# Transformer layer with cosine attention, causal attention and four gated experts

A Trainium2 kernel in raw Bass, and a series of changes to it. Each change is traced through the code, then its result is given.

The kernel normalises the input, projects it, and splits cosine and rotary queries and keys into bf16 parts that are transposed through two PSUM banks called `aux`. A loop of `ITERS` = 8 trips then handles one batch and one group of four heads per trip: `pe` computes scores into two alternating PSUM slots, `act` writes their exponentials to `probs`, and `pe` sums values in `acc`. `dve` empties the `aux` banks and `acc`, `sp` lays out the transposed parts by DMA, and `pool` pads the values. Later loops over `CHUNKS` = 4 apply the output projection, the gate and the experts. Every engine runs its own stream, and semaphores order them; many semaphores start with a credit that `dve` adds.

## The inputs

The reference program's inputs, by name, type and shape:

~~~text
L0_attn_x: float32 [2, 1024, 128]
L0_attn_Wq: float32 [128, 128]
L0_attn_Wk: float32 [128, 128]
L0_attn_Wv: float32 [128, 128]
L0_attn_g_scale: float32 []
L0_ffn_g1: float32 [128]
L0_ffn_g2: float32 [128]
L0_ffn_wq: float32 [128, 128]
L0_ffn_wk: float32 [128, 32]
L0_ffn_wv: float32 [128, 32]
L0_ffn_wo: float32 [128, 128]
L0_ffn_gate: float32 [128, 4]
L0_ffn_w1: float32 [4, 128, 384]
L0_ffn_w2: float32 [4, 384, 128]
L0_ffn_w3: float32 [4, 128, 384]
~~~

## The kernel

This version passes the check below. Parts that the changes do not touch are left out, as marked.

~~~python
from contextlib import ExitStack
import concourse.bass as bass
from concourse import mybir
F32 = mybir.dt.float32
BF16 = mybir.dt.bfloat16
ALU = mybir.AluOpType
ACT = mybir.ActivationFunctionType
AX = mybir.AxisListType
ds = bass.ds
P = 128
BATCH, SEQ, DIM = 2, 1024, 128
TILES = BATCH * SEQ // P
SEQ_TILES = SEQ // P
CT = 4
CHUNKS = TILES // CT
CHUNK = CT * P
HEADS, KV_HEADS, HD = 16, 4, 8
GROUP = 4
GROUPS = HEADS // GROUP
ITERS = BATCH * GROUPS
PARTS = 4
HEAD_COLS = PARTS * HD
WINDOW = 3 * HD
TERMS = 3 * WINDOW
Q_WINDOWS, K_WINDOWS = (0, 0, HD), (0, HD, 0)
QK_HEADS = 2 * HEADS
ROPE_HEADS = HEADS + KV_HEADS
QK_COLS, ROPE_COLS, V_COLS = 2 * DIM, ROPE_HEADS * HD, DIM + KV_HEADS * HD
EXPERTS, HIDDEN = 4, 384
HT = HIDDEN // P
LN_EPS, RMS_EPS, NORM_EPS = 1e-5, 1.1920928955078125e-07, 1e-12
MASKED = -1e30
BIG = 3e38
BANK = 512
SLOT = 2 * BANK
COS_STEPS = [(j, h, 1) for j in range(SEQ_TILES) for h in range(GROUP)]
CAUSAL_STEPS = ([(j, h, 1) for j in range(4) for h in range(GROUP)]
                + [(j, h, 2) for j in (4, 5) for h in (0, 2)] + [(6, 0, 4), (7, 0, 4)])
STEPS = len(COS_STEPS) + len(CAUSAL_STEPS)
MAX_PIECES = [(t, p) for t in range(SEQ_TILES) for p in range(1 + t // 4)]
COS_JOBS = ([("key", 0, 0), ("query", 0, 0), ("out_causal", 0, 0), ("out_causal", 1, 0)]
            + [("max", h, n) for h in (0, 1) for n in range(len(MAX_PIECES))] + [("neg_max", 0, 0)]
            + [("max", h, n) for h in (2, 3) for n in range(len(MAX_PIECES))] + [("neg_max", 1, 0)])
CAUSAL_JOBS = [("cos", 0, 0), ("cos", 1, 0), ("out_cos", 0, 0), ("out_cos", 1, 0)]
COS_ISSUED = [2, 2, 2, 4] + [min(4 + 2 * (i + 1), len(COS_JOBS) - 1) for i in range(26)] + [len(COS_JOBS)] * 2
CAUSAL_ISSUED = [2] * 7 + [3, 3] + [4] * (len(CAUSAL_STEPS) - 9)
JOBS = len(COS_JOBS) + len(CAUSAL_JOBS)
FIRST_JOBS = 2
assert STEPS % 2 == 0 and JOBS % 2 == 0 and FIRST_JOBS % 2 == 0
TILE_CREDIT = 2 * SEQ_TILES
RES_CREDIT = 3
LAID = {"q_cos": 48 * GROUP, "k_cos": 48 * GROUP, "query": 48 * GROUP, "key": 48, "neg_max": 32}
def build(nc, x, wq_cos, wk_cos, wv_cos, g_scale, g1, g2, wq, wk, wv, wo, gate, w1, w2, w3,
          cos_table, sin_table, out):
    ctx = ExitStack()
    with ctx:
        def sb(name, shape, dt=F32):
            return ctx.enter_context(nc.sbuf_tensor(name, shape, dt))
        def sem(name):
            return ctx.enter_context(nc.semaphore(name))
# ... lines 61 to 72 left out
        ident = sb("ident", [P, P])
        ident_b = sb("ident_b", [P, P], BF16)
        mask_q = sb("mask_q", [P, P], BF16)
        mask_k = sb("mask_k", [P, P], BF16)
        stat = sb("stat", [P, TILES, 6])
        s_mean, s_diff, s_var = sb("s_mean", [P, TILES]), sb("s_diff", [P, TILES]), sb("s_var", [P, TILES])
        roots = sb("roots", [P, 2, TILES])
        scales = sb("scales", [P, 2, TILES])
        parts_cos = sb("parts_cos", [P, TILES * QK_HEADS * HEAD_COLS], BF16)
        parts_rope = sb("parts_rope", [P, TILES * ROPE_HEADS * HEAD_COLS + P - HEAD_COLS], BF16)
        v_cos = sb("v_cos", [P, TILES * DIM])
        v_causal = sb("v_causal", [P, TILES * KV_HEADS * HD])
        q_cos_t = sb("q_cos_t", [TERMS, GROUP, SEQ], BF16)
        k_cos_t = sb("k_cos_t", [TERMS, GROUP, SEQ], BF16)
        q_causal_t = sb("q_causal_t", [TERMS + 1, GROUP, SEQ], BF16)
        k_causal_t = sb("k_causal_t", [TERMS + 1, SEQ], BF16)
        parts_t = {n: sb(f"parts_t_{n}", [P, SEQ], BF16) for n in ("q_cos", "k_cos", "query", "key")}
        neg_max_t = sb("neg_max_t", [2 * SEQ_TILES, 2, P], BF16)
        v_cos_pad = sb("v_cos_pad", [P, SEQ_TILES, GROUP, 32])
        v_causal_pad = sb("v_causal_pad", [P, SEQ_TILES, 32])
        neg_piece = sb("neg_piece", [P, GROUP, SEQ_TILES, 2])
        neg_max = sb("neg_max", [P, GROUP, SEQ_TILES], BF16)
        out_t = sb("out_t", [P, 2, SEQ])
        recip = sb("recip", [P, 2, CT, GROUP])
        att_cos = sb("att_cos", [P, ITERS * SEQ_TILES * 32])
        att_causal = sb("att_causal", [P, (ITERS + 1) * SEQ_TILES * 32])
        probs = sb("probs", [P, 2, GROUP, SEQ])
        room = probs[:, :, :, :].rearrange("p a h s -> p (a h s)")
        def part(start, size):
            return room[:, start:start + size]
# ... lines 103 to 119 left out
        logits = sb("logits", [P, TILES, EXPERTS])
        g_exp, g_rank = sb("g_exp", [P, TILES, EXPERTS]), sb("g_rank", [P, TILES, EXPERTS])
        g_cmp = sb("g_cmp", [P, 6, TILES])
        comb = sb("comb", [P, TILES * EXPERTS])
        ps = ctx.enter_context(nc.psum_tensor("ps", [P, 8, BANK], F32))
        acc = ps[:, 4:6, :]
        aux = [ps[:, 6 + i, :] for i in range(2)]
        aux_b = [a.bitcast(BF16) for a in aux]
        def slot(n):
            return ps[:, 2 * (n % 2):2 * (n % 2) + 2, :].rearrange("p b n -> p (b n)")
        s_x = [sem(f"x_landed{i}") for i in range(CHUNKS)]
        s_wqkv, s_small, s_w_rest, s_rope_t = sem("wqkv_landed"), sem("small_landed"), sem("rest_landed"), sem("tables_landed")
        s_const, s_clear = sem("constants_made"), sem("buffers_cleared")
        s_wscaled = sem("weights_scaled")
        s_dve0, s_stats, s_root0 = sem("dve_steps_stats"), sem("stats_made"), sem("roots_made")
        s_xn, s_xn_saved = sem("xn_staged"), sem("xn_saved")
        s_xt_ps, s_xt, s_proj = sem("xt_in_psum"), sem("xt_ready"), sem("projected")
        s_sq, s_vc, s_nsq, s_nroot = sem("squares_ready"), sem("v_copied"), sem("norm_squares_ready"), sem("norms_ready")
        s_dve1, s_rin, s_rope = sem("dve_steps_proj"), sem("rope_input_ready"), sem("rope_steps")
        s_again = sem("high_parts_again")
        s_hi, s_mid, s_res, s_lo = sem("high_parts"), sem("middle_parts"), sem("residues"), sem("low_parts")
        s_sc, s_pr = sem("scores_ready"), sem("probs_ready")
        s_pv, s_accfree = sem("key_tiles_used"), sem("acc_copied")
        s_fill, s_free = sem("aux_filled"), sem("aux_read")
        s_negmax, s_norm = sem("neg_max_ready"), sem("recips_ready")
        s_laid = {n: sem(f"laid_{n}") for n in ("q_cos", "k_cos", "query", "key", "neg_max")}
        s_va, s_vb = sem("v_cos_padded"), sem("v_causal_padded")
        s_f1 = {n: sem("f1_" + n) for n in ("staged", "t_ps", "t", "wo", "x1", "sq", "ssq", "sum", "y")}
        s_f2 = {n: sem("f2_" + n) for n in ("ms", "root", "r2", "xs", "t_ps", "t_stage", "t", "gate", "logits", "dve", "exp", "comb")}
        s_f3 = {n: sem("f3_" + n) for n in ("up", "silu", "h", "y", "y_used", "stored")}
        block = ctx.enter_context(nc.Block())
        def step_view(n, j, heads, causal):
            s = slot(n)
            if not causal or j < 4:
                return s[:, (j * P if causal else 0):SEQ].unsqueeze(1)
            width = SEQ - j * P
            if heads == 2:
                return s.rearrange("p (h n) -> p h n", h=2)[:, :, 0:width]
            return s[:, 0:heads * width].rearrange("p (h n) -> p h n", h=heads)
        @block.sync
        def _(sp):
            for c in range(CHUNKS):
                b, t0 = divmod(c * CT, SEQ_TILES)
                src = x[b, t0 * P:(t0 + CT) * P, :].rearrange("(t p) d -> p t d", p=P)
                dst = x_tok[:, c * CHUNK:(c + 1) * CHUNK].rearrange("p (t d) -> p t d", t=CT)
                sp.dma_start(dst, src).then_inc(s_x[c], 16)
            sp.dma_start(w_1[:, :, :], w1.rearrange("e i h -> i e h")).then_inc(s_w_rest, 16)
            sp.dma_start(w_3[:, :, :], w3.rearrange("e i h -> i e h")).then_inc(s_w_rest, 16)
            sp.dma_start(w_2[:, :, :], w2.rearrange("e (h i) d -> i (e h) d", i=P)).then_inc(s_w_rest, 16)
            sp.dma_start(w_o[:, :], wo).then_inc(s_w_rest, 16)
            sp.dma_start(w_gate[:, :], gate).then_inc(s_w_rest, 16)
            def lay_out(name, dst, windows, heads):
                for w, row in enumerate(windows):
                    for h in range(heads):
                        to = dst[w * WINDOW:(w + 1) * WINDOW, h, :] if heads > 1 else dst[w * WINDOW:(w + 1) * WINDOW, :]
                        sp.dma_start(to, parts_t[name][h * HEAD_COLS + row:h * HEAD_COLS + row + WINDOW, :])\
                          .then_inc(s_laid[name], 16)
            def lay_out_cos(base):
                sp.wait_ge(s_free, base + 3)
                lay_out("q_cos", q_cos_t, Q_WINDOWS, GROUP)
                sp.wait_ge(s_free, base + 4)
                lay_out("k_cos", k_cos_t, K_WINDOWS, GROUP)
            lay_out_cos(0)
            with sp.Fori(0, ITERS) as it:
                base = it * JOBS + FIRST_JOBS
                sp.wait_ge(s_free, base + 3)
                lay_out("key", k_causal_t, K_WINDOWS, 1)
                sp.wait_ge(s_free, base + 4)
                lay_out("query", q_causal_t, Q_WINDOWS, GROUP)
                for a in range(2):
                    sp.wait_ge(s_free, base + (COS_JOBS.index(("neg_max", a, 0)) + 3))
                    sp.dma_start(q_causal_t[TERMS:TERMS + 1, 2 * a:2 * a + 2, :], neg_max_t[:, a, :]).then_inc(s_laid["neg_max"], 16)
                lay_out_cos(base + len(COS_JOBS))
            for name in ("q_cos", "k_cos"):
                sp.wait_ge(s_laid[name], (ITERS + 2) * LAID[name])
            for c in range(CHUNKS):
                b, t0 = divmod(c * CT, SEQ_TILES)
                dst = out[b, t0 * P:(t0 + CT) * P, :].rearrange("(t p) d -> p t d", p=P)
                sp.wait_ge(s_f3["y_used"], (c + 1) * EXPERTS + 2)
                sp.dma_start(dst, x_tok[:, c * CHUNK:(c + 1) * CHUNK].rearrange("p (t d) -> p t d", t=CT))\
                  .then_inc(s_f3["stored"], 16)
            sp.wait_ge(s_f3["stored"], 16 * CHUNKS)
        @block.gpsimd
        def _(pool):
            pool.memset(ident[:, :], 0.0).then_inc(s_const, 1)
            pool.memset(ident_b[:, :], 0.0).then_inc(s_const, 1)
            pool.memset(mask_q[:, :], 0.0).then_inc(s_const, 1)
            pool.memset(mask_k[:, :], 0.0).then_inc(s_const, 1)
            pool.wait_ge(s_const, 4)
            for m in (ident, ident_b):
                pool.affine_select(out=m[:, :], in_=m[:, :], compare_op=ALU.not_equal, fill=1.0,
                                   base=0, pattern=[[-1, P]], channel_multiplier=1).then_inc(s_const, 1)
            pool.affine_select(out=mask_q[:, :], in_=mask_q[:, :], compare_op=ALU.is_ge, fill=MASKED,
                               base=0, pattern=[[-1, P]], channel_multiplier=1).then_inc(s_const, 1)
            pool.affine_select(out=mask_k[:, :], in_=mask_k[:, :], compare_op=ALU.is_ge, fill=MASKED,
                               base=0, pattern=[[1, P]], channel_multiplier=-1).then_inc(s_const, 1)
            pool.memset(v_cos_pad[:, :, :, HD:], 0.0).then_inc(s_clear, 1)
            pool.memset(v_causal_pad[:, :, HD:], 0.0).then_inc(s_clear, 1)
            pool.memset(neg_piece[:, :, :, :], BIG).then_inc(s_clear, 1)
            pool.memset(out_t[:, 1, :], 1.0).then_inc(s_clear, 1)
            pool.wait_ge(s_clear, 6)
            pool.memset(v_cos_pad[:, :, :, HD:HD + 1], 1.0).then_inc(s_clear, 1)
            pool.memset(v_causal_pad[:, :, HD:HD + 1], 1.0).then_inc(s_clear, 1)
            pool.wait_ge(s_rope_t, 32)
            with pool.Fori(0, CHUNKS) as c:
                pool.wait_ge(s_xn, CT * c + CT)
                pool.tensor_copy(xn[:, ds(c * CHUNK, CHUNK)], xn_stage).then_inc(s_xn_saved, 1)
                pool.wait_ge(s_rin, c + 1)
                pool.wait_ge(s_lo, 2 * c + 1)
                heads = CT * ROPE_HEADS
                table = ds((c % 2) * CT * HD, CT * HD)
# ... lines 231 to 249 left out
            with pool.Fori(0, ITERS) as it:
                b, g = it // GROUPS, it % GROUPS
                pool.wait_ge(s_pv, it * (2 * SEQ_TILES) + (TILE_CREDIT - SEQ_TILES))
                src = v_cos[:, ds(b * (SEQ_TILES * DIM) + g * (GROUP * HD), SEQ_TILES * DIM - (GROUPS - 1) * GROUP * HD)]
                for t in range(SEQ_TILES):
                    one = src[:, t * DIM:t * DIM + GROUP * HD].rearrange("p (h d) -> p h d", h=GROUP)
                    ins = pool.tensor_copy(v_cos_pad[:, t, :, 0:HD], one)
                ins.then_inc(s_va, 1)
                pool.wait_ge(s_pv, it * (2 * SEQ_TILES) + TILE_CREDIT)
                width = KV_HEADS * HD
                src = v_causal[:, ds(b * (SEQ_TILES * width) + g * HD, SEQ_TILES * width - (KV_HEADS - 1) * HD)]
                for t in range(SEQ_TILES):
                    ins = pool.tensor_copy(v_causal_pad[:, t, 0:HD], src[:, t * width:t * width + HD])
                ins.then_inc(s_vb, 1)
            pool.wait_ge(s_free, 2 + FIRST_JOBS + ITERS * JOBS + 2)
            with pool.Fori(0, CHUNKS) as c:
                b, t0 = c // 2, (c % 2) * CT
# ... lines 267 to 280 left out
        def _(act):
# ... lines 282 to 292 left out
            with act.Fori(0, CHUNKS) as c:
                act.wait_ge(s_xt_ps, c + 1)
                act.wait_ge(s_proj, c + 1)
                act.activation(xn_t, ps[:, 6, :], ACT.Copy).then_inc(s_xt, 1)
                act.wait_ge(s_proj, c + 2)
                act.wait_ge(s_nsq, c + 1)
                act.activation(squares.rearrange("p (t n) -> p t n", t=CT), ps[:, 0:CT, 0:QK_COLS],
                               ACT.Square).then_inc(s_sq, 1)
                v_ps = ps[:, 4:6, 0:2 * V_COLS].rearrange("p b (t n) -> p b t n", t=2)
                act.activation(v_cos[:, ds(c * CHUNK, CHUNK)].rearrange("p (b t n) -> p b t n", b=2, t=2),
                               v_ps[:, :, :, 0:DIM], ACT.Copy).then_inc(s_vc, 1)
                act.wait_ge(s_nsq, c + 2)
                act.activation(norms, norms, ACT.Sqrt).then_inc(s_nroot, 1)
                a_parts = parts_cos[:, ds(c * (CT * QK_HEADS * HEAD_COLS), CT * QK_HEADS * HEAD_COLS)]\
# ... lines 307 to 310 left out
                rope_h = rope_a.rearrange("p (h d) -> p h d", d=HD)
                act.wait_ge(s_res, 3 * c + (RES_CREDIT + 1))
                act.activation(a_parts[:, :, 0, :], unit_h, ACT.Copy).then_inc(s_hi, 1)
                act.wait_ge(s_rope, 4 * c + 4)
                act.activation(r_parts[:, :, 0, :], rope_h, ACT.Copy).then_inc(s_hi, 1)
                act.wait_ge(s_res, 3 * c + (RES_CREDIT + 2))
                act.activation(a_parts[:, :, 1, :], unit_h, ACT.Copy).then_inc(s_mid, 1)
                act.wait_ge(s_res, 3 * c + (RES_CREDIT + 3))
                act.activation(r_parts[:, :, 1, :], rope_h, ACT.Copy).then_inc(s_mid, 1)
            with act.Fori(0, ITERS) as it:
                for n, (j, h, heads) in enumerate(COS_STEPS + CAUSAL_STEPS):
                    causal = n >= len(COS_STEPS)
                    tile = j + SEQ_TILES * causal
                    if h == 0:
                        act.wait_ge(s_pv, it * (2 * SEQ_TILES) + (tile - 1 + TILE_CREDIT))
                    act.wait_ge(s_sc, it * STEPS + (n + 1))
                    first = j * P if causal else 0
                    act.activation(probs[:, j % 2, h:h + heads, first:SEQ], step_view(n, j, heads, causal),
                                   ACT.Exp).then_inc(s_pr, 1)
            with act.Fori(0, CHUNKS) as c:
                act.wait_ge(s_f1["t_ps"], c + 2)
                act.wait_ge(s_f1["wo"], c + 1)
                act.activation(att_stage_t, ps[:, 0, :], ACT.Copy).then_inc(s_f1["t"], 1)
                act.wait_ge(s_f1["x1"], c + 2)
                act.wait_ge(s_f1["ssq"], c + 1)
                act.activation(f_stage, xn[:, ds(c * CHUNK, CHUNK)], ACT.Square).then_inc(s_f1["sq"], 1)
            act.wait_ge(s_f2["ms"], 1)
            act.activation(sum_sq[:, :], sum_sq[:, :], ACT.Sqrt).then_inc(s_f2["root"], 1)
# ... lines 339 to 346 left out
            with act.Fori(0, CHUNKS) as c:
                for k in range(EXPERTS * HT):
                    act.wait_ge(s_f3["up"], c * (EXPERTS * HT) + (k + 1))
                    act.wait_ge(s_f3["h"], c * (EXPERTS * HT) + (k + 1))
                    act.activation(gated[k % 2], ps[:, k % 2, :], ACT.Silu).then_inc(s_f3["silu"], 1)
        @block.vector
        def _(dve):
            step0 = [0]
            def link(ins):
                step0[0] += 1
                ins.then_inc(s_dve0, 1)
                dve.wait_ge(s_dve0, step0[0])
            for s, n in ((s_proj, 1), (s_nsq, 1), (s_lo, 1), (s_res, RES_CREDIT), (s_pr, 2), (s_pv, TILE_CREDIT),
                         (s_free, 2), (s_accfree, 1), (s_f1["t_ps"], 1), (s_f1["wo"], 1), (s_f1["x1"], 1),
                         (s_f1["ssq"], 1), (s_f2["gate"], 1), (s_f2["t"], 1), (s_f2["logits"], 1),
                         (s_f3["h"], 2), (s_f3["y"], 2), (s_f3["y_used"], 2)):
                dve.sem_inc(s, n)
            for name, n in LAID.items():
                dve.sem_inc(s_laid[name], n)
            dve.memset(k_causal_t[64:TERMS + 1, :], 1.0).then_inc(s_clear, 1)
            dve.memset(parts_rope[:, TILES * ROPE_HEADS * HEAD_COLS:], 0.0).then_inc(s_clear, 1)
            for t in range(TILES):
                dve.wait_ge(s_x[t // CT], 16)
                ins = dve.bn_stats(stat[:, t, :], x_tok[:, t * DIM:(t + 1) * DIM])
            link(ins)
# ... lines 372 to 393 left out
            with dve.Fori(0, CHUNKS) as c:
# ... lines 395 to 401 left out
                dve.tensor_reduce(norms, squares.rearrange("p (h d) -> p h d", d=HD), AX.X, ALU.add)\
                   .then_inc(s_nsq, 1)
                dve.tensor_tensor(rope_in.rearrange("p (t n) -> p t n", t=CT), ps[:, 0:CT, QK_COLS:QK_COLS + ROPE_COLS],
                                  r1.unsqueeze(2).to_broadcast([P, CT, ROPE_COLS]), ALU.mult).then_inc(s_rin, 1)
# ... lines 406 to 419 left out
                dve.tensor_tensor(unit.rearrange("p (t h d) -> p t h d", t=CT, d=HD),
                                  ps[:, 0:CT, 0:QK_COLS].rearrange("p t (h d) -> p t h d", d=HD),
                                  inv_norms.rearrange("p (t h) -> p t h", t=CT).unsqueeze(3)
                                  .to_broadcast([P, CT, QK_HEADS, HD]), ALU.mult).then_inc(s_res, 1)
                a_parts = parts_cos[:, ds(c * (CT * QK_HEADS * HEAD_COLS), CT * QK_HEADS * HEAD_COLS)]\
                    .rearrange("p (h s d) -> p h s d", s=PARTS, d=HD)
# ... lines 426 to 429 left out
                dve.wait_ge(s_hi, 2 * c + 1)
                dve.tensor_tensor(unit_h, unit_h, a_parts[:, :, 0, :], ALU.subtract).then_inc(s_res, 1)
                dve.wait_ge(s_hi, 2 * c + 2)
                dve.tensor_tensor(rope_h, rope_h, r_parts[:, :, 0, :], ALU.subtract).then_inc(s_res, 1)
                dve.wait_ge(s_mid, 2 * c + 1)
                dve.tensor_tensor(a_parts[:, :, 2, :], unit_h, a_parts[:, :, 1, :], ALU.subtract).then_inc(s_lo, 1)
                dve.wait_ge(s_mid, 2 * c + 2)
                dve.tensor_tensor(r_parts[:, :, 2, :], rope_h, r_parts[:, :, 1, :], ALU.subtract).then_inc(s_lo, 1)
                dve.wait_ge(s_lo, 2 * c + 3)
                dve.wait_ge(s_xn_saved, c + 1)
            def empty_slot(base, index, kind, a, b, it):
                k = index % 2
                dve.wait_ge(s_fill, base + (index + 1))
                if kind in ("cos", "query", "key"):
                    name = ("q_cos", "k_cos")[a] if kind == "cos" else kind
                    rows = HEAD_COLS if kind == "key" else P
                    dve.wait_ge(s_laid[name], (it + 1) * LAID[name])
                    dve.tensor_copy(parts_t[name][0:rows, :], aux_b[k][0:rows, :]).then_inc(s_free, 1)
                elif kind == "neg_max":
                    dve.wait_ge(s_laid["neg_max"], (it + 1) * LAID["neg_max"])
                    dve.tensor_copy(neg_max_t[:, a, :], aux_b[k][0:2 * SEQ_TILES, 0:P]).then_inc(s_free, 1)
                elif kind == "max":
                    t, piece = MAX_PIECES[b]
                    width = min((t + 1) * P - piece * BANK, BANK)
                    dve.tensor_reduce(neg_piece[:, a, t, piece:piece + 1], aux[k][:, 0:width], AX.X, ALU.max,
                                      negate=True).then_inc(s_free, 1)
            def normalise(base, index, step, dst):
                k = index % 2
                o = aux[k].rearrange("p (t h d) -> p t h d", t=CT, h=GROUP)
                dve.wait_ge(s_fill, base + (index + 1))
                dve.reciprocal(recip[:, k, :, :], o[:, :, :, HD]).then_inc(s_norm, 1)
                dve.wait_ge(s_norm, step)
                dve.tensor_tensor(dst.rearrange("p (t h d) -> p t h d", t=CT, h=GROUP), o[:, :, :, 0:HD],
                                  recip[:, k, :, :].unsqueeze(3).to_broadcast([P, CT, GROUP, HD]),
                                  ALU.mult).then_inc(s_free, 1)
            def copy_acc(which, tiles_done):
                dve.wait_ge(s_pv, tiles_done)
                dve.tensor_copy(out_t[:, which, :], acc.rearrange("p b n -> p (b n)")).then_inc(s_accfree, 1)
            cols, half_cols = SEQ_TILES * 32, CT * 32
            for n in range(FIRST_JOBS):
                empty_slot(0, n, "cos", n, 0, 0)
            with dve.Fori(0, ITERS) as it:
                base = it * JOBS
                tiles = it * (2 * SEQ_TILES)
                for n, (kind, a, b) in enumerate(COS_JOBS):
                    if kind == "out_causal":
                        normalise(base, FIRST_JOBS + n, it * 4 + (a + 1),
                                  att_causal[:, ds(it * cols + a * half_cols, half_cols)])
                    else:
                        empty_slot(base, FIRST_JOBS + n, kind, a, b, it)
                    if kind == "max" and b == len(MAX_PIECES) - 1:
                        dve.wait_ge(s_free, base + (FIRST_JOBS + n + 1 + 2))
                        dve.tensor_tensor(neg_max[:, a, :], neg_piece[:, a, :, 0], neg_piece[:, a, :, 1],
                                          ALU.min).then_inc(s_negmax, 1)
                copy_acc(0, tiles + (SEQ_TILES + TILE_CREDIT))
                for n, (kind, a, b) in enumerate(CAUSAL_JOBS):
                    index = FIRST_JOBS + len(COS_JOBS) + n
                    if kind == "out_cos":
                        normalise(base, index, it * 4 + (a + 3),
                                  att_cos[:, ds(it * cols + a * half_cols, half_cols)])
                    else:
                        empty_slot(base, index, kind, a, b, it + 1)
                copy_acc(1, tiles + (2 * SEQ_TILES + TILE_CREDIT))
            for a in range(2):
                normalise(ITERS * JOBS, FIRST_JOBS + a, ITERS * 4 + (a + 1),
                          att_causal[:, ITERS * cols + a * half_cols:ITERS * cols + (a + 1) * half_cols])
            with dve.Fori(0, CHUNKS) as c:
                chunk = ds(c * CHUNK, CHUNK)
                dve.wait_ge(s_f1["wo"], c + 2)
# ... lines 499 to 522 left out
            def link2(ins):
                steps2[0] += 1
                ins.then_inc(s_f2["dve"], 1)
                dve.wait_ge(s_f2["dve"], steps2[0])
# ... lines 527 to 549 left out
                def add_expert(e):
                    dve.wait_ge(s_f3["y"], c * EXPERTS + (e + 3))
                    if e:
                        dve.wait_ge(s_f3["y_used"], c * EXPERTS + (e + 2))
                    for t in range(CT):
                        acc_t = x_tok[:, ds(c * CHUNK + t * DIM, DIM)]
                        ins = dve.scalar_tensor_tensor(
                            out=acc_t, in0=ps[:, 4 + e % 2, t * DIM:(t + 1) * DIM],
                            scalar=comb[:, ds(c * (CT * EXPERTS) + (t * EXPERTS + e), 1)], in1=acc_t,
                            op0=ALU.mult, op1=ALU.add)
                    ins.then_inc(s_f3["y_used"], 1)
# ... lines 561 to 572 left out
        def _(pe):
            pe.wait_ge(s_const, 8)
            pe.wait_ge(s_wscaled, 3)
            with pe.Fori(0, CHUNKS) as c:
# ... lines 577 to 580 left out
                pe.wait_ge(s_xt, c + 1)
                pe.wait_ge(s_res, 3 * c + (RES_CREDIT - 2))
                for t in range(CT):
                    pe.matmul(ps[:, t, 0:QK_COLS + ROPE_COLS], xn_t[:, t * P:(t + 1) * P], w_qk[:, :],
                              start=True, stop=True)
                for t in range(CT):
                    v_out = ps[:, 4 + t // 2, (t % 2) * V_COLS:(t % 2 + 1) * V_COLS]
                    ins = pe.matmul(v_out, xn_t[:, t * P:(t + 1) * P], w_v[:, :], start=True, stop=True)
                ins.then_inc(s_proj, 1)
            pe.wait_ge(s_clear, 8)
            pe.wait_ge(s_again, 2 * CHUNKS)
            pe.wait_ge(s_lo, 2 * CHUNKS + 1)
            def aux_job(base, index, kind, a, b, batch, group):
                k = index % 2
                pe.wait_ge(s_free, base + (index + 1))
                if kind in ("cos", "query", "key"):
                    if kind == "cos":
                        flat, heads, first, step = parts_cos, QK_HEADS, a * HEADS, GROUP
                    elif kind == "query":
                        flat, heads, first, step = parts_rope, ROPE_HEADS, 0, GROUP
                    else:
                        flat, heads, first, step = parts_rope, ROPE_HEADS, HEADS, 1
                    for t in range(SEQ_TILES):
                        src = flat[:, ds(batch * (SEQ_TILES * heads * HEAD_COLS) + group * (step * HEAD_COLS)
                                         + (t * heads + first) * HEAD_COLS, P)]
                        ins = pe.transpose(aux_b[k][:, t * P:(t + 1) * P], src, ident_b[:, :])
                elif kind == "neg_max":
                    ins = pe.transpose(aux_b[k][0:2 * SEQ_TILES, 0:P],
                                       neg_max[:, 2 * a:2 * a + 2, :].rearrange("p h t -> p (h t)"), ident_b[:, :])
                elif kind == "max":
                    t, piece = MAX_PIECES[b]
                    width = min((t + 1) * P - piece * BANK, BANK)
                    last = piece == t // 4
                    ins = pe.matmul(aux[k][:, 0:width], q_causal_t[0:TERMS, a, t * P:(t + 1) * P],
                                    k_causal_t[0:TERMS, piece * BANK:piece * BANK + width], start=True, stop=True)
                    if last:
                        ins = pe.matmul(aux[k][:, width - P:width], ident_b[:, :], mask_q[:, :], start=False, stop=True,
                                        skip_group_check=True)
                else:
                    which = int(kind == "out_causal")
                    for t in range(CT):
                        lo = (a * CT + t) * P
                        ins = pe.transpose(aux[k][:, t * P:(t + 1) * P], out_t[:, which, lo:lo + P], ident[:, :])
                ins.then_inc(s_fill, 1)
            def scores(n, j, h, heads, causal):
                s = slot(n)
                for i in range(heads):
                    if causal:
                        width = SEQ - j * P
                        keys, queries = k_causal_t[:, j * P:(j + 1) * P], q_causal_t[:, h + i, :]
                        place = j * P if heads == 1 else (i * BANK if heads == 2 else i * width)
                    else:
                        width, place = SEQ, 0
                        keys, queries = k_cos_t[:, h, j * P:(j + 1) * P], q_cos_t[:, h, :]
                    done = 0
                    while done < width:
                        at = place + done
                        n_cols = min(width - done, BANK - at % BANK)
                        q0 = SEQ - width + done
                        first = at % BANK == 0 or i == 0 or heads == 2
                        ins = pe.matmul(s[:, at:at + n_cols], keys, queries[:, q0:q0 + n_cols], start=first,
                                        stop=True, skip_group_check=True)
                        if causal and done == 0:
                            ins = pe.matmul(s[:, at:at + P], ident_b[:, :], mask_k[:, :], start=False, stop=True,
                                            skip_group_check=True)
                        done += n_cols
                ins.then_inc(s_sc, 1)
            def values(j, quarter, causal):
                lo, hi = max(quarter * 256, j * P if causal else 0), (quarter + 1) * 256
                bank, at = divmod(lo, BANK)
                for h in range(GROUP):
                    v = v_causal_pad[:, j, :] if causal else v_cos_pad[:, j, h, :]
                    ins = pe.matmul(acc[32 * h:32 * h + 32, bank, at:at + hi - lo], v, probs[:, j % 2, h, lo:hi],
                                    start=(j == 0 and at == 0), stop=True, skip_group_check=True)
                return ins
            for n in range(FIRST_JOBS):
                aux_job(0, n, "cos", n, 0, 0, 0)
            with pe.Fori(0, ITERS) as it:
                batch, group = it // GROUPS, it % GROUPS
                next_batch, next_group = ((it + 1) % ITERS) // GROUPS, ((it + 1) % ITERS) % GROUPS
                base = it * JOBS
                def next_job(n):
                    kind, a, b = (COS_JOBS + CAUSAL_JOBS)[n]
                    if kind == "out_causal":
                        pe.wait_ge(s_accfree, it * 2 + 1)
                    elif kind == "out_cos":
                        pe.wait_ge(s_accfree, it * 2 + 2)
                    elif kind == "max" and a == b == 0:
                        pe.wait_ge(s_laid["key"], (it + 2) * LAID["key"])
                        pe.wait_ge(s_laid["query"], (it + 2) * LAID["query"])
                    elif kind == "neg_max":
                        pe.wait_ge(s_negmax, it * GROUP + (2 * a + 2))
                    of_next = kind == "cos"
                    aux_job(base, FIRST_JOBS + n, kind, a, b,
                            next_batch if of_next else batch, next_group if of_next else group)
                def value_quarter(j, quarter, causal, steps_done):
                    first = quarter == (j // 2 if causal else 0)
                    if first:
                        pe.wait_ge(s_pr, it * STEPS + (steps_done + 2))
                    if first and j == 0:
                        pe.wait_ge(s_vb if causal else s_va, it + 1)
                        pe.wait_ge(s_accfree, it * 2 + (1 + causal))
                    ins = values(j, quarter, causal)
                    if quarter == 3:
                        ins.then_inc(s_pv, 1)
                pending, n, issued = [], 0, 0
                for causal, steps, plan in ((False, COS_STEPS, COS_ISSUED), (True, CAUSAL_STEPS, CAUSAL_ISSUED)):
                    for name in ("neg_max",) if causal else ("q_cos", "k_cos"):
                        pe.wait_ge(s_laid[name], (it + 2) * LAID[name])
                    before = issued
                    for i, (j, h, heads) in enumerate(steps):
                        pe.wait_ge(s_pr, it * STEPS + (n + 1))
                        scores(n, j, h, heads, causal)
                        n += 1
# ... lines 695 to 702 left out
                for quarter in pending:
                    value_quarter(*quarter)
            pe.wait_ge(s_accfree, ITERS * 2 + 1)
            for a in range(2):
                aux_job(ITERS * JOBS, FIRST_JOBS + a, "out_causal", a, 0, 0, 0)
# ... lines 708 to 734 left out
                def down(e):
                    pe.wait_ge(s_f3["h"], c * (EXPERTS * HT) + ((e + 1) * HT + 2))
                    pe.wait_ge(s_f3["y_used"], c * EXPERTS + (e + 1))
                    for t in range(CT):
                        for h in range(HT):
                            ins = pe.matmul(ps[:, 4 + e % 2, t * DIM:(t + 1) * DIM],
                                            hidden[e % 2][:, h, t * P:(t + 1) * P], w_2[:, e * HT + h, :],
                                            start=h == 0, stop=h == HT - 1)
                    ins.then_inc(s_f3["y"], 1)
# ... lines 744 to 754 left out
def kernel(**inputs):
# ... lines 756 to 763 left out
    def tiled(table):
        table = table.astype(_np.float32).reshape(SEQ_TILES, P, HD)
        return _np.ascontiguousarray(table.transpose(1, 0, 2).reshape(P, SEQ_TILES * HD))
# ... lines 767 to 777 left out
    for name, a in arrays.items():
        feeds[f"in_{name}"] = _np.ascontiguousarray(a)
        aps[name] = nc.dram_tensor(f"in_{name}", a.shape, _mybir.dt.float32, kind="ExternalInput").ap()
    result = nc.dram_tensor("out_dram", (BATCH, SEQ, DIM), _mybir.dt.float32, kind="ExternalOutput").ap()
# ... lines 782 to 784 left out
~~~

## The check

Each version is built for the chip and then run in the instruction-level simulator with its race detector on. The run must end, and the outputs must be finite and agree with the reference within bounds. A version can fail by a data race (a PSUM bank conflict among them), a semaphore race, a deadlock, NaN or inf, wrong values, a read of memory that it has not written, or a refusal by the build. The simulator fills memory that was never written with NaN and refuses most reads of bytes that still belong to an earlier tile.

## Change 1, to the kernel above

~~~diff
--- before.py
+++ after.py
@@ -190,8 +190,6 @@
                     sp.wait_ge(s_free, base + (COS_JOBS.index(("neg_max", a, 0)) + 3))
                     sp.dma_start(q_causal_t[TERMS:TERMS + 1, 2 * a:2 * a + 2, :], neg_max_t[:, a, :]).then_inc(s_laid["neg_max"], 16)
                 lay_out_cos(base + len(COS_JOBS))
-            for name in ("q_cos", "k_cos"):
-                sp.wait_ge(s_laid[name], (ITERS + 2) * LAID[name])
             for c in range(CHUNKS):
                 b, t0 = divmod(c * CT, SEQ_TILES)
                 dst = out[b, t0 * P:(t0 + CT) * P, :].rearrange("(t p) d -> p t d", p=P)
~~~

The change removes the two waits on `s_laid["q_cos"]` and `s_laid["k_cos"]` that `sp` makes after the `ITERS` loop and before the output stores. Two things are to be checked: whether the transfers of the last `lay_out_cos` call are known to have landed by the time the kernel ends, and whether no later access of `parts_t`, `q_cos_t` or `k_cos_t` relies on the removed waits.

`lay_out("q_cos", q_cos_t, Q_WINDOWS, GROUP)` starts 3 × 4 = 12 transfers that add 16 each, so one call adds 192 to `s_laid["q_cos"]`; `k_cos` counts the same way. `dve` adds a credit of 192, and `lay_out_cos` is called once before the loop and eight times in it, which makes 192 + 9 × 192 = 1920. In the last trip `empty_slot` for a `cos` job waits for (7 + 2) × 192 = 1728, and `pe` waits for `(it + 2) * LAID[name]`, also 1728. Both cover eight calls. The removed pair asked for (8 + 2) × 192 = 1920, the ninth call; `sp` now goes on to `s_f3["y_used"]` and `s_f3["stored"]`, which count other work.

The ninth call carries parts chosen by `((it + 1) % ITERS)`, iteration 0 again, for a trip that does not come. The accesses in the eight trips are ordered by the waits up to 1728, so the stored values do not depend on it. What breaks is the check's rule: the last 12 increments of each semaphore are left unordered when the program ends.

Verdict: it fails with a semaphore race.

Result: the version failed with a semaphore race.

~~~text
SemaphoreRace: The program ends on core 0 but no engine of the core is ordered after these semaphore increments. Wait for each on core 0 before the program ends (a plain Pool drain also waits for Pool's own DMAs):
  semaphore $139 laid_q_cos: SP (I-126) (incremented it to 1744), SP (I-127) (incremented it to 1760), SP (I-128) (incremented it to 1776), 8 more, and last SP (I-137) (incremented it to 1920)
  semaphore $140 laid_k_cos: SP (I-141) (incremented it to 1744), SP (I-142) (incremented it to 1760), SP (I-143) (incremented it to 1776), 8 more, and last SP (I-152) (incremented it to 1920)
~~~

## Change 2, to the kernel above

~~~diff
--- before.py
+++ after.py
@@ -651,7 +651,7 @@
                 for h in range(GROUP):
                     v = v_causal_pad[:, j, :] if causal else v_cos_pad[:, j, h, :]
                     ins = pe.matmul(acc[32 * h:32 * h + 32, bank, at:at + hi - lo], v, probs[:, j % 2, h, lo:hi],
-                                    start=(j == 0 and at == 0), stop=True, skip_group_check=True)
+                                    start=(j == 0 and at == 0), stop=(j == SEQ_TILES - 1), skip_group_check=True)
                 return ins
             for n in range(FIRST_JOBS):
                 aux_job(0, n, "cos", n, 0, 0, 0)
~~~

The change makes the matmuls in `values` set `stop` only for key tile `SEQ_TILES - 1`, where every matmul set it before. Two things are to be checked: whether every column of `acc` that `copy_acc` reads may be read given the `stop` flag of its last matmul, and whether accumulation in `acc` across key tiles depends on `start` alone.

For cosine attention every key tile writes all four quarters, so tile 7 sets `stop` on all 1024 columns. For causal attention `lo` is `max(quarter * 256, j * P)`; tile 7 writes only columns 896 to 1023, and columns 0 to 895 end on a matmul without `stop`. `copy_acc` reads them all after `dve.wait_ge(s_pv, tiles_done)`, a count that `pe` raises on the final matmul of `quarter == 3` for each tile. The Trainium skill's PSUM page states that the last-matmul flag has no observable effect, and that a synchronised read in the middle of a group is allowed. The matmuls also carry `skip_group_check=True`.

The `start` expression is untouched. At `j == 0` it is set for quarters 0 and 2, where `at` is 0, once per head in that head's own 32 partitions, which clears the written bits of that bank and quadrant. Quarters 1 and 3 then overwrite where bits are clear, and tiles 1 to 7 add where bits are set. None of these bits is changed by `stop`, so both sums in `acc` stay the same.

Verdict: it passes the check.

Result: the version passed the check.

## Change 3, to the kernel above

~~~diff
--- before.py
+++ after.py
@@ -466,8 +466,8 @@
                 dve.wait_ge(s_pv, tiles_done)
                 dve.tensor_copy(out_t[:, which, :], acc.rearrange("p b n -> p (b n)")).then_inc(s_accfree, 1)
             cols, half_cols = SEQ_TILES * 32, CT * 32
-            for n in range(FIRST_JOBS):
-                empty_slot(0, n, "cos", n, 0, 0)
+            for n, (kind, a) in enumerate((("cos", 0), ("cos", 1), ("key", 0), ("query", 0))):
+                empty_slot(0, n, kind, a, 0, 0)
             with dve.Fori(0, ITERS) as it:
                 base = it * JOBS
                 tiles = it * (2 * SEQ_TILES)
@@ -481,8 +481,9 @@
                         dve.wait_ge(s_free, base + (FIRST_JOBS + n + 1 + 2))
                         dve.tensor_tensor(neg_max[:, a, :], neg_piece[:, a, :, 0], neg_piece[:, a, :, 1],
                                           ALU.min).then_inc(s_negmax, 1)
-                copy_acc(0, tiles + (SEQ_TILES + TILE_CREDIT))
                 for n, (kind, a, b) in enumerate(CAUSAL_JOBS):
+                    if n == 2:
+                        copy_acc(0, tiles + (SEQ_TILES + TILE_CREDIT))
                     index = FIRST_JOBS + len(COS_JOBS) + n
                     if kind == "out_cos":
                         normalise(base, index, it * 4 + (a + 3),
~~~

The change makes `dve` call `empty_slot` for a `key` and a `query` job before the `ITERS` loop, and moves `copy_acc(0, ...)` behind the two `cos` entries of `CAUSAL_JOBS`. Two things are to be checked: whether each `aux` fill is emptied exactly once, so that `s_free` keeps the count its waiters expect, and whether `pe` can reach those `cos` fills before `s_accfree` rises.

`dve` gives `s_free` a credit of 2, and each `empty_slot` adds 1. Before the loop it now empties indices 0 to 3. The `key` call waits for `s_laid["key"]` at 48, which the credit alone meets, copies into `parts_t["key"]` and lifts `s_free` to 5. In trip 0 of `sp`, `base` is 2, so `sp.wait_ge(s_free, base + 3)` passes and `lay_out("key", k_causal_t, K_WINDOWS, 1)` starts three transfers that read `parts_t["key"]`.

`COS_JOBS[0]` is `("key", 0, 0)`, index `FIRST_JOBS + n` = 2 again. Its fill wait asks for 3, long passed, and its `s_laid` wait asks for the same 48. The copy overwrites `parts_t["key"]` with nothing ordering it behind those transfers, whose end is at 48 + 48 = 96. The repeated `query` job has the same fault, and `s_free` runs two too high, but both come after this copy in `dve`'s stream.

The moved `copy_acc(0, ...)` stands behind all 54 entries of `COS_JOBS`, so trip 0 has already raced on its first job.

Verdict: it fails with a data race.

Result: the version failed with a data race.

~~~text
RaceCondition: Single-core race (core 0)
WRITE(parts_t_key) without proper synchronization with prior op READ(parts_t_key) that updates laid_key to 64, but this WRITE only waited on laid_key >= 48. The prior op is SDMA packets on HWDGE queue of SP (qSPDynamicHW) engines 0,1,2,3,4,5,6,7,8,9,10,11 (#33 on engine 0).
Prior Instruction I-97 :  SP DMACopy wait:S[aux_read]>=R[SP_tmp_94] out=[dt.bfloat16@k_causal_t_set:[[1024, 24], [1, 1024]]] in=[dt.bfloat16@parts_t_key_set:[[1024, 24], [1, 1024]]] queue=qSPDynamicHW mode=Copy oob_is_err=True cce_op=AluOpType.bypass single_packet=False ant_dge_precooked=False  update:S[laid_key]+=16
Current Instruction I-1261 : DVE TensorCopy wait:S[laid_key]>=R[DVE_tmp_1258] out=[dt.bfloat16@parts_t_key_set:[[1024, 32], [1, 1024]]] in=[dt.bfloat16@ps_set+6144:[[8192, 32], [1, 1024]]]  update:S[aux_read]++1
~~~

## Change 4, to the kernel above

~~~diff
--- before.py
+++ after.py
@@ -323,7 +323,7 @@
                     tile = j + SEQ_TILES * causal
                     if h == 0:
                         act.wait_ge(s_pv, it * (2 * SEQ_TILES) + (tile - 1 + TILE_CREDIT))
-                    act.wait_ge(s_sc, it * STEPS + (n + 1))
+                    act.wait_ge(s_sc, it * STEPS + (n + 2))
                     first = j * P if causal else 0
                     act.activation(probs[:, j % 2, h:h + heads, first:SEQ], step_view(n, j, heads, causal),
                                    ACT.Exp).then_inc(s_pr, 1)
@@ -356,7 +356,7 @@
                 step0[0] += 1
                 ins.then_inc(s_dve0, 1)
                 dve.wait_ge(s_dve0, step0[0])
-            for s, n in ((s_proj, 1), (s_nsq, 1), (s_lo, 1), (s_res, RES_CREDIT), (s_pr, 2), (s_pv, TILE_CREDIT),
+            for s, n in ((s_proj, 1), (s_nsq, 1), (s_lo, 1), (s_res, RES_CREDIT), (s_sc, 1), (s_pr, 2), (s_pv, TILE_CREDIT),
                          (s_free, 2), (s_accfree, 1), (s_f1["t_ps"], 1), (s_f1["wo"], 1), (s_f1["x1"], 1),
                          (s_f1["ssq"], 1), (s_f2["gate"], 1), (s_f2["t"], 1), (s_f2["logits"], 1),
                          (s_f3["h"], 2), (s_f3["y"], 2), (s_f3["y_used"], 2)):
~~~

The change raises the threshold of the `s_sc` wait in `act` by one and has `dve` add one credit to `s_sc` at the start. Two things are to be checked: whether passing the new wait still means that `scores` has finished step `n` before `Exp` reads its slot, and whether the last step of each iteration can reach its threshold without a further `scores` call.

`scores` adds 1 to `s_sc` on the last matmul of each call, and `dve` now adds 1 once in its opening loop of `dve.sem_inc(s, n)`. For step `n` of trip `it`, `act` waits for `it * STEPS + (n + 2)` with `STEPS` = 54. With the credit in, that value needs it × 54 + n + 1 finished calls, which includes step `n`. If the credit were still missing, one more call would be needed, so `Exp` could never start too soon. The Trainium skill's TensorE page states that matmuls complete in program order, so the increment on the last matmul covers every column of the slot that `step_view` reads.

The last step of a trip is n = 53, and it asks for it × 54 + 55. The credit and 54 × (it + 1) calls give 1 + 54 × it + 54, the same number. In trip 7 both sides are 433, with no call beyond the 432 that exist. The `sem_inc` loop has no wait in front of it, so the credit itself depends on no other engine.

Verdict: it passes the check.

Result: the version passed the check.

## Change 5, to the kernel above

~~~diff
--- before.py
+++ after.py
@@ -639,7 +639,7 @@
                         q0 = SEQ - width + done
                         first = at % BANK == 0 or i == 0 or heads == 2
                         ins = pe.matmul(s[:, at:at + n_cols], keys, queries[:, q0:q0 + n_cols], start=first,
-                                        stop=True, skip_group_check=True)
+                                        stop=not (causal and done == 0), skip_group_check=True)
                         if causal and done == 0:
                             ins = pe.matmul(s[:, at:at + P], ident_b[:, :], mask_k[:, :], start=False, stop=True,
                                             skip_group_check=True)
~~~

The change clears `stop` on the score matmul in `scores` that a `mask_k` matmul follows, and leaves it set on the others. Two things are to be checked: whether the columns of that matmul beyond the `P` columns of the mask may be read by the `Exp` activation, and whether the `mask_k` matmul still adds onto the scores already in its columns.

At j = 0 the score matmul with `done == 0` writes columns 0 to 511 of its slot, and the `mask_k` matmul writes 0 to 127 with `stop=True`. Columns 128 to 511 therefore end on a matmul without `stop`; for j = 6 the same holds for the upper 128 of each head's 256 columns. `act` reads the slot only after `s_sc`, which is raised on the final matmul of the call, and matmuls complete in program order. The Trainium skill's PSUM page says that setting the last-matmul flag changes nothing observable, so these columns hold the finished score.

`start=first` stays as it was. It is set at a bank's first column, for `i == 0` and for `heads == 2`; otherwise, as for i = 1 at column 256 with j = 6, the bank's earlier `start` left the bits clear and the score overwrites. Either way the score sets the bits of its columns. A part with `done > 0` begins at a bank boundary, so its `start` clears another bank. The `mask_k` matmul with `start=False` finds set bits and adds.

Verdict: it passes the check.

Result: the version passed the check.

## Change 6, to the kernel above

This one passes the check and is taken as given; later changes start from it.

~~~diff
--- before.py
+++ after.py
@@ -129,7 +129,7 @@
             return ps[:, 2 * (n % 2):2 * (n % 2) + 2, :].rearrange("p b n -> p (b n)")
         s_x = [sem(f"x_landed{i}") for i in range(CHUNKS)]
         s_wqkv, s_small, s_w_rest, s_rope_t = sem("wqkv_landed"), sem("small_landed"), sem("rest_landed"), sem("tables_landed")
-        s_const, s_clear = sem("constants_made"), sem("buffers_cleared")
+        s_const, s_clear, s_rows = sem("constants_made"), sem("buffers_cleared"), sem("rows_cleared")
         s_wscaled = sem("weights_scaled")
         s_dve0, s_stats, s_root0 = sem("dve_steps_stats"), sem("stats_made"), sem("roots_made")
         s_xn, s_xn_saved = sem("xn_staged"), sem("xn_saved")
@@ -142,7 +142,7 @@
         s_pv, s_accfree = sem("key_tiles_used"), sem("acc_copied")
         s_fill, s_free = sem("aux_filled"), sem("aux_read")
         s_negmax, s_norm = sem("neg_max_ready"), sem("recips_ready")
-        s_laid = {n: sem(f"laid_{n}") for n in ("q_cos", "k_cos", "query", "key", "neg_max")}
+        s_laid = {n: sem(f"laid_{n}") for n in LAID}
         s_va, s_vb = sem("v_cos_padded"), sem("v_causal_padded")
         s_f1 = {n: sem("f1_" + n) for n in ("staged", "t_ps", "t", "wo", "x1", "sq", "ssq", "sum", "y")}
         s_f2 = {n: sem("f2_" + n) for n in ("ms", "root", "r2", "xs", "t_ps", "t_stage", "t", "gate", "logits", "dve", "exp", "comb")}
~~~

## Change 7, on top of change 6

~~~diff
--- before.py
+++ after.py
@@ -82,10 +82,10 @@
         parts_rope = sb("parts_rope", [P, TILES * ROPE_HEADS * HEAD_COLS + P - HEAD_COLS], BF16)
         v_cos = sb("v_cos", [P, TILES * DIM])
         v_causal = sb("v_causal", [P, TILES * KV_HEADS * HD])
-        q_cos_t = sb("q_cos_t", [TERMS, GROUP, SEQ], BF16)
-        k_cos_t = sb("k_cos_t", [TERMS, GROUP, SEQ], BF16)
-        q_causal_t = sb("q_causal_t", [TERMS + 1, GROUP, SEQ], BF16)
-        k_causal_t = sb("k_causal_t", [TERMS + 1, SEQ], BF16)
+        q_cos_t = sb("q_cos_t", [P, GROUP, SEQ], BF16)
+        k_cos_t = sb("k_cos_t", [P, GROUP, SEQ], BF16)
+        q_causal_t = sb("q_causal_t", [P, GROUP, SEQ], BF16)
+        k_causal_t = sb("k_causal_t", [P, SEQ], BF16)
         parts_t = {n: sb(f"parts_t_{n}", [P, SEQ], BF16) for n in ("q_cos", "k_cos", "query", "key")}
         neg_max_t = sb("neg_max_t", [2 * SEQ_TILES, 2, P], BF16)
         v_cos_pad = sb("v_cos_pad", [P, SEQ_TILES, GROUP, 32])
~~~

The change declares `q_cos_t`, `k_cos_t`, `q_causal_t` and `k_causal_t` with `P` partitions in place of `TERMS` or `TERMS + 1`. Two things are to be checked: whether every row of these buffers that the matmuls in `scores` contract has been written with the value it needs, and whether the explicit row ranges in `lay_out`, `aux_job` and the memset of `k_causal_t` still name the intended rows.

`lay_out` writes `dst[w * WINDOW:(w + 1) * WINDOW, h, :]` for three windows of `WINDOW` = 24, which is rows 0 to 71. For `k_cos_t` that is the whole buffer when it has `TERMS` = 72 rows. It now has 128, and `scores` takes `k_cos_t[:, h, j * P:(j + 1) * P]` and `q_cos_t[:, h, :]`, so the contraction runs over rows 72 to 127 too. The waits of `pe` on `s_laid` for `q_cos` and `k_cos` at 2 × 192 = 384 in trip 0 only show that rows 0 to 71 have landed. The first cosine step, j = 0 and h = 0, reads 56 rows of `k_cos_t` that `lay_out` does not fill. On a chip their leftover contents would enter the scores.

The explicit ranges still name the intended rows: `q_causal_t[0:TERMS, ...]` and `k_causal_t[0:TERMS, ...]` in `aux_job` stop at row 71, and `k_causal_t[64:TERMS + 1, :]` ends at row 72. The causal branch of `scores` has the same fault above row 72, but its steps follow the 32 of `COS_STEPS`.

Verdict: it reads memory that it has not written, or goes out of bounds.

Result: the version read memory that it had not written, or went out of bounds.

~~~text
RuntimeError: Attempt to read data for sbuf tensor k_cos_t (id: 35) accessed memory that's partially uninitialized
~~~
